# Two-layer transformer: retention, cross-attention, experts, memory attention and quantised feed-forward

A Trainium2 kernel in raw Bass, and a series of changes to it. Each change is traced through the code, then its result is given.

One program computes two transformer layers over 8 batches of 56 tokens, with a separate instruction stream for the sync, pool, scalar, tensor and vector engines. The cross-attention part streams each batch's context through two `ctxT` buffers: the tensor engine makes keys for batch b + 1 while the softmax of batch b, with its maximum subtracted, moves between PSUM, the vector, pool and scalar engines. Hardware loops cover most batches and Python calls the rest, so wait counts inside a loop are expressions in the loop register. Named semaphores order every hand-over between engines, and a `Link` object makes an engine wait for its own previous instruction. A later stage attends to the same context again with a loop over the 8 batches, using `e_ctxT`, `e_S`, `e_M` and PSUM banks 2 to 7.

## The inputs

The reference program's inputs, by name, type and shape:

~~~text
x: float32 [8, 56, 256]
ctx_2048: float32 [8, 1500, 256]
mask_BxS2_bk0: bool [8, 1500]
L0_attn_w_q: float32 [256, 256]
L0_attn_b_q: float32 [256]
L0_attn_w_k: float32 [256, 256]
L0_attn_b_k: float32 [256]
L0_attn_w_v: float32 [256, 256]
L0_attn_b_v: float32 [256]
L0_attn_w_g: float32 [256, 256]
L0_attn_b_g: float32 [256]
L0_attn_w_o: float32 [256, 256]
L0_attn_b_o: float32 [256]
L0_attn_gn_weight: float32 [256]
L0_attn_gn_bias: float32 [256]
L0_xattn_ln_w: float32 [256]
L0_xattn_ln_b: float32 [256]
L0_xattn_wq: float32 [2048, 256]
L0_xattn_wq_scale: float32 []
L0_xattn_q_in_scale: float32 [256]
L0_xattn_wqx: float32 [2048, 256]
L0_xattn_wqx_scale: float32 []
L0_xattn_qx_in_scale: float32 [256]
L0_xattn_wk: float32 [1024, 256]
L0_xattn_wk_scale: float32 []
L0_xattn_k_in_scale: float32 [256]
L0_xattn_wv: float32 [1024, 256]
L0_xattn_wv_scale: float32 []
L0_xattn_v_in_scale: float32 [256]
L0_xattn_w_kv_x: float32 [2048, 256]
L0_xattn_qln_w: float32 [128]
L0_xattn_qln_b: float32 [128]
L0_xattn_kln_w: float32 [128]
L0_xattn_kln_b: float32 [128]
L0_xattn_qxln_w: float32 [128]
L0_xattn_qxln_b: float32 [128]
L0_xattn_kxln_w: float32 [128]
L0_xattn_kxln_b: float32 [128]
L0_xattn_wproj: float32 [256, 4096]
L0_xattn_proj_w_scale: float32 []
L0_xattn_proj_in_scale: float32 []
L0_xattn_proj_smooth: float32 [4096]
L0_ffn_gate_w: float32 [8, 256]
L0_ffn_w_gate: float32 [8, 128, 256]
L0_ffn_w_up: float32 [8, 128, 256]
L0_ffn_w_down: float32 [8, 256, 128]
L0_ffn_sh_gate: float32 [256, 256]
L0_ffn_sh_up: float32 [256, 256]
L0_ffn_sh_down: float32 [256, 256]
L0_ffn_se_gate_w: float32 [1, 256]
L1_attn_W_q: float32 [256, 256]
L1_attn_W_kv: float32 [256, 256]
L1_attn_W_o: float32 [256, 256]
L1_ffn_SU_ug: float32 [256]
L1_ffn_SU_dp: float32 [1024]
L1_ffn_Wscale_ug: float32 [2048]
L1_ffn_Wscale_dp: float32 [256]
L1_ffn_W_up: float32 [1024, 256]
L1_ffn_W_gate: float32 [1024, 256]
L1_ffn_W_down: float32 [256, 1024]
~~~

## The kernel

This version passes the check below. Parts that the changes do not touch are left out, as marked.

~~~python
from contextlib import ExitStack
import numpy as np
import concourse.bass as bass
from concourse import mybir
F32 = mybir.dt.float32
BF16 = mybir.dt.bfloat16
U16 = mybir.dt.uint16
U32 = mybir.dt.uint32
U8 = mybir.dt.uint8
ALU = mybir.AluOpType
ACT = mybir.ActivationFunctionType
AX = mybir.AxisListType
P = 128
B, N, C = 8, 56, 256
TOK = B * N
CT = C // P
PAIR = 2 * N
NP = B // 2
SC = 1500
TP = 125
TT = SC // TP
D = 128
G = 8
NH = 16
HEADS0, HD0 = 8, 32
HEADS1, HD1 = 16, 16
QG = 2 * N
QB = G * QG
E, TOPK = 8, 2
ET = E + C // P
INTER = 1024
IT = INTER // P
EPS = 1e-5
# ... lines 34 to 36 left out
SCALE_D = 1.0 / float(np.sqrt(D))
CHUNK = 4
NQKX = 2 * NH + G
def column_map():
    sizes = dict(bq=2, bqs=2, bk=2, bks=2, ln_w=2, ln_b=2, s_q=2, s_k=2, s_v=2, s_qx=2,
                 qln_w=1, qln_b=1, kln_w=1, kln_b=1, qxln_w=1, qxln_b=1, kxln_w=1,
                 smooth=32, su_ug=2, su_dp=8, ws_up=8, ws_gate=8,
                 q_ws=1, qx_ws=1, k_ws=1, v_ws=1, p_in=1, p_ws=1)
    at, out = 0, {}
    for k, n in sizes.items():
        out[k] = (at, n)
        at += n
    return out, at
def const_map():
    sizes = dict(ident=P, ones=P, cos=N, sin=N, hmask=4, decay=HEADS0 * N, tri=PAIR,
                 dft_c=P, dft_n=P, idft_c=P, idft_n=P, had=P, iota=E)
    at, out = 0, {}
    for k, n in sizes.items():
        out[k] = (at, n)
        at += n
    return out, at
def constants():
    where, width = const_map()
    out = np.zeros((P, width), np.float32)
    def put(name, a):
        at, n = where[name]
        out[:a.shape[0], at:at + n] = a
# ... lines 64 to 86 left out
    put("iota", np.tile(np.arange(E), (P, 1)))
    return out
def program(nc, a, out):
    cmap, ncols = column_map()
    kmap, nconst = const_map()
    with ExitStack() as ctx:
        def place(stack):
            return lambda name, shape, dt=F32: stack.enter_context(nc.sbuf_tensor(name, shape, dt))
        class Semaphores(dict):
            def __missing__(self, name):
                self[name] = ctx.enter_context(nc.semaphore(name))
                return self[name]
        S = Semaphores()
        PS = ctx.enter_context(nc.psum_tensor("PS", [P, 8, 512], F32))
# ... lines 101 to 112 left out
        def const(name, parts=P, n=None):
            at, width = kmap[name]
            return cst[0:parts, at:at + (n or width)]
        def col(name, j=0, parts=P, n=1):
            return cols[0:parts, cmap[name][0] + j:cmap[name][0] + j + n]
        DC = dict(r_q=0, r_k=2, r_v=4, r_qx=6, r_smooth=8, q_ws2=40, k_ws2=41, qx_ws2=42, p_scale=43,
                  qx_w=44, qx_b=45, su=46, fd=48, gate64=56, half_gate64=64)
        def dcol(name, j=0, parts=P, n=1):
            return derived[0:parts, DC[name] + j:DC[name] + j + n]
        ROW_BV, ROW_BG, ROW_GNW, ROW_GNB, ROW_BO, ROW_WSDP = range(6)
        def row(j, parts=PAIR):
            return rows[0:parts, j * C:(j + 1) * C]
        def over(ap, axis, n):
            ap = ap.unsqueeze(axis)
            shape = list(ap.shape)
            shape[axis] = n
            return ap.broadcast_to(shape)
# ... lines 130 to 204 left out
        za = sh("za", [P, 2, CT, TOK])
        vT1 = sh("vT1", [P, CT, TOK])
        holo.close()
        memory = ExitStack()
        sy = place(memory)
        e_ctxn = sy("e_ctxn", [TP, TT, C]); e_ctxT = sy("e_ctxT", [P, CT, SC])
        e_S = sy("e_S", [TP, TT, N]); e_M = sy("e_M", [TP, P]); e_Z = sy("e_Z", [TP, N])
        e_mx = sy("e_mx", [N, 1]); e_diag = sy("e_diag", [N, N]); e_r = sy("e_r", [P, N])
        e_O = sy("e_O", [P, CT, TOK])
        masku = sy("masku", [TP, B, TT], U8); maskf = sy("maskf", [TP, B, TT]); maska = sy("maska", [TP, B, TT])
        mcount = sy("mcount", [TP, B]); valid = sy("valid", [P, B])
        memory.close()
        ffn = ExitStack()
        sf = place(ffn)
        wug = sf("wug", [P, CT, 2 * INTER]); wug2 = sf("wug2", [P, CT, 2 * INTER])
        wd1 = sf("wd1", [P, IT, C]); wd2 = sf("wd2", [P, IT, C])
        h2 = sf("h2", [P, IT, TOK])
        ffn.close()
        tail.close()
        RSQRTS = ("a_ln", "a_gn", "b_ln1", "b_ln2", "d_ln", "h_ln", "h_n", "e_ln", "f_ln")
        TURNS = ("a", "b", "d", "h", "e", "f")
        class Link:
            def __init__(self, eng, name):
                self.eng, self.sem, self.n, self.offset = eng, S[name], 0, 0
            def __call__(self, ins):
                self.n += 1
                ins.then_inc(self.sem, 1)
                self.eng.wait_ge(self.sem, self.n + self.offset)
        def dve_norm_stats(dve, link, src):
            for i in range(NP):
                last = dve.bn_stats(st[:, i, :], src[:, i, :])
            link(last)
            for i in range(NP):
                last = dve.bn_aggr(mv[:, i, :], st[:, i, :])
            link(last)
        def dve_newton(dve, link, parts, n, out=None):
            v, r, t = rs[0:parts, 0, 0:n], rs[0:parts, 1, 0:n], rs[0:parts, 2, 0:n]
            o = rs[0:parts, 3, 0:n] if out is None else out
            link(dve.tensor_tensor(t, r, r, ALU.mult))
            link(dve.tensor_tensor(t, t, v, ALU.mult))
            link(dve.tensor_scalar(t, t, -0.5, 1.5, ALU.mult, ALU.add))
            link(dve.tensor_tensor(o, r, t, ALU.mult))
        def act_rsqrt(act, link, name, parts, n):
            act.wait_ge(S["rsqrt_value"], RSQRTS.index(name) + 1)
            link(act.activation(rs[0:parts, 1, 0:n], rs[0:parts, 0, 0:n], ACT.Ln))
            act.activation(rs[0:parts, 1, 0:n], rs[0:parts, 1, 0:n], ACT.Exp, scale=-0.5)\
               .then_inc(S["rsqrt_estimate"], 1)
        def dve_layernorm(dve, link, name, src, dst):
            dve_norm_stats(dve, link, src)
            dve.tensor_scalar(rs[0:PAIR, 0, 0:NP], mv[:, :, 1], EPS, None, ALU.add)\
               .then_inc(S["rsqrt_value"], 1)
            dve.wait_ge(S["rsqrt_estimate"], RSQRTS.index(name) + 1)
            dve_newton(dve, link, PAIR, NP)
            for i in range(NP):
                last = dve.tensor_scalar(dst[:, i, :], src[:, i, :], mv[:, i, 0:1],
                                         rs[0:PAIR, 3, i:i + 1], ALU.subtract, ALU.mult)
            return last
        def pe_turn_rows(pe, name, src):
            pe.wait_ge(S["rows_ready"], TURNS.index(name) + 1)
            for h in range(CT):
                for i in range(NP):
                    last = pe.transpose(PS[:, h, i * PAIR:(i + 1) * PAIR], src[:, i, h * P:(h + 1) * P],
                                        ident[0:PAIR, 0:PAIR])
                last.then_inc(S["turned"], 1)
        def act_keep_turned(act, name, dst):
            for h in range(CT):
                act.wait_ge(S["turned"], CT * TURNS.index(name) + h + 1)
                act.copy(dst[:, h, :], PS[:, h, 0:TOK]).then_inc(S["kept"], 1)
        def dve_round(dve, link, src, b16, e16, work, dst, scaled=None):
            if scaled is None:
                link(dve.tensor_scalar(b16, src, FP8_MAX, -FP8_MAX, ALU.min, ALU.max))
            link(dve.tensor_scalar(e16.bitcast(U16), b16.bitcast(U16), 0x7F80, None, ALU.bitwise_and))
            link(dve.tensor_scalar(work, e16, FP8_TINY, ROUND3, ALU.max, ALU.mult))
            link(dve.tensor_tensor(src, b16, work, ALU.add))
            return dve.tensor_tensor(dst, src, work, ALU.subtract)
        block = ctx.enter_context(nc.Block())
        @block.sync
        def _(sp):
# ... lines 283 to 292 left out
            for i in range(NP):
                sp.wait_ge(S["b_heads_turned"], 10 * (i + 1))
                sp.dma_start(a["qx_d"][:, 2 * i:2 * i + 2, :], qxTi[:].rearrange("p s h n -> p s (h n)"))\
                  .then_inc(S["b_qx_stored"], 16)
            sp.wait_ge(S["c_done"], B)
            sp.dma_start(wk[:], a["wk_x"]).then_inc(S["ld_wk"], 16)
            sp.dma_start(ctxT[0][:], a["ctxT"][0]).then_inc(S["ld_ctxT_even"], 16)
            sp.dma_start(ctxn[:], a["ctxn"][0]).then_inc(S["ld_ctxn"], 16)
            sp.wait_ge(S["b_qx_stored"], 16 * NP)
            sp.dma_start(qxb[:], a["qx_d"][:, 0, :]).then_inc(S["ld_qx"], 16)
            sp.dma_start(wv[:], a["wv_x"]).then_inc(S["ld_wv"], 16)
            def loads_for_next(b, par):
                sp.wait_ge(S["m_scores"], TT * b)
                sp.dma_start(ctxT[1 - par][:], a["ctxT"][bass.ds(b + 1, 1)].rearrange("o p k t -> (o p) k t")
                             if not isinstance(b, int) else a["ctxT"][b + 1])\
                  .then_inc(S["ld_ctxT_even" if par else "ld_ctxT_odd"], 16)
                sp.wait_ge(S["m_qp_ps"], b + 1)
                sp.dma_start(qxb[:], a["qx_d"][:, bass.ds(b + 1, 1), :].rearrange("p o n -> p (o n)")
                             if not isinstance(b, int) else a["qx_d"][:, b + 1, :]).then_inc(S["ld_qx"], 16)
                sp.wait_ge(S["m_pv"], b + 1)
                sp.dma_start(ctxn[:], a["ctxn"][bass.ds(b + 1, 1)].rearrange("o p t c -> (o p) t c")
                             if not isinstance(b, int) else a["ctxn"][b + 1]).then_inc(S["ld_ctxn"], 16)
            with sp.Fori(0, NP - 1) as i:
                for par in range(2):
                    loads_for_next(2 * i + par, par)
            loads_for_next(B - 2, 0)
            sp.wait_ge(S["m_done"], B)
# ... lines 320 to 328 left out
            sp.wait_ge(S["x4_ready"], 2)
            sp.dma_start(masku[:], a["mask"]).then_inc(S["ld_mask"], 16)
            def memory_loads(b):
                sp.wait_ge(S["e_scores"], b)
                sp.dma_start(e_ctxT[:], a["ctxT"][bass.ds(b, 1)].rearrange("o p k t -> (o p) k t"))\
                  .then_inc(S["ld_e_ctxT"], 16)
                sp.wait_ge(S["e_pv"], b)
                sp.dma_start(e_ctxn[:], a["ctxn"][bass.ds(b, 1)].rearrange("o p t c -> (o p) t c"))\
                  .then_inc(S["ld_e_ctxn"], 16)
# ... lines 338 to 343 left out
        def _(pool):
            link = Link(pool, "pool_link")
            for n, (k, s) in enumerate((("q", "s_q"), ("k", "s_k"), ("qx", "s_qx"))):
                w = w_proj_x[k]
                heads = w.shape[2] // D
                pool.wait_ge(S["b_wmean"], n + 1)
                view = w[:].rearrange("p k (h d) -> p (k h) d", d=D)
                link(pool.tensor_tensor(view, view, over(wmean[:, 0:CT * heads], 2, D), ALU.subtract))
                for t in range(CT):
                    last = pool.tensor_scalar(w[:, t, :], w[:, t, :], col(s, t), None, ALU.mult)
                last.then_inc(S["b_weights"], 1)
            pool.wait_ge(S["ld_wx"], 64)
            for t in range(CT):
                last = pool.tensor_scalar(w_proj_x["v"][:, t, :], w_proj_x["v"][:, t, :], col("s_v", t),
                                          None, ALU.mult)
            last.then_inc(S["b_weights"], 1)
            pool.wait_ge(S["m_wkmean"], 1)
            view = wk[:].rearrange("p k (h d) -> p (k h) d", d=D)
            pool.tensor_tensor(view, view, over(wkmean[:], 2, D), ALU.subtract).then_inc(S["m_wk"], 1)
            POOL_LINKS = TT - 2
            def shifts_and_sums(b):
                pool.wait_ge(S["m_Mb"], b + 1)
                for t in range(TT):
                    pool.tensor_tensor(Sx[:, t, :], Sx[:, t, :], Mb[0:TP, :], ALU.subtract)\
                        .then_inc(S["m_shifted"], 1)
                pool.wait_ge(S["m_zs_ps"], b)
                for t in range(1, TT):
                    pool.wait_ge(S["m_P"], TT * b + t + 1)
                    ins = pool.tensor_tensor(Zx[:], Sx[:, 0, :] if t == 1 else Zx[:], Sx[:, t, :], ALU.add)
                    if t < TT - 1:
                        link(ins)
                    else:
                        ins.then_inc(S["m_Z"], 1)
            with pool.Fori(0, NP - 1) as i:
                n0 = link.n
                for par in range(2):
                    link.offset = i * (2 * POOL_LINKS)
                    shifts_and_sums(2 * i + par)
                assert link.n - n0 == 2 * POOL_LINKS
            link.n += (NP - 2) * 2 * POOL_LINKS
            link.offset = 0
            for b in (B - 2, B - 1):
                shifts_and_sums(b)
        @block.scalar
        def _(act):
            link = Link(act, "act_link")
            act_rsqrt(act, link, "a_ln", PAIR, NP)
            act_keep_turned(act, "a", yT_a)
            for f in range(CT):
# ... lines 393 to 458 left out
            def key_squares(b, t):
                act.wait_ge(S["m_kp_ps"], TT * b + t + 1)
                if isinstance(b, int) and b == 0 and t < 2:
                    pass
                else:
                    act.wait_ge(S["m_ksum"], TT * b + t - 1)
                act.activation(sqx[:, t % 2, :].rearrange("p (k n) -> p k n", k=2),
                               PS[0:TP, 2 * (t % 2):2 * (t % 2) + 2, :], ACT.Square).then_inc(S["m_ksq"], 1)
            def key_estimate(b):
                act.wait_ge(S["m_kvar"], b + 1)
                link(act.activation(rs[0:TP, 1, 0:TT * G], rs[0:TP, 0, 0:TT * G], ACT.Ln))
                act.activation(rs[0:TP, 1, 0:TT * G], rs[0:TP, 1, 0:TT * G], ACT.Exp, scale=-0.5)\
                   .then_inc(S["m_kest"], 1)
            def exps(b, t):
                act.wait_ge(S["m_shifted"], TT * b + t + 1)
                act.activation(Sx[:, t, :], Sx[:, t, :], ACT.Exp).then_inc(S["m_P"], 1)
            def act_sequence(b, par, has_next):
                act.wait_ge(S["m_qp_ps"], b + 1)
                for h in range(2):
                    last = act.copy(Qp[:, h, :].rearrange("p (k n) -> p k n", k=2),
                                    PS[:, 4 + 2 * h:6 + 2 * h, 0:448])
                last.then_inc(S["m_Qp"], 1)
                for t in range(4):
                    if has_next:
                        key_squares(b + 1, t)
                act.wait_ge(S["m_mb_ps"], b + 1)
                act.wait_ge(S["m_x"], b)
                act.copy(Mb[0:TP, :].rearrange("p (k n) -> p k n", k=2), PS[0:TP, 6:8, 0:448])\
                   .then_inc(S["m_Mb"], 1)
                for t in range(4, TT):
                    if has_next:
                        key_squares(b + 1, t)
                    exps(b, t - 4)
                if has_next:
                    key_estimate(b + 1)
                for t in range(TT - 4, TT):
                    exps(b, t)
                act.wait_ge(S["m_pv"], b + 1)
                for h in range(2):
                    last = act.copy(Ox[:, h, :].rearrange("p (k n) -> p k n", k=2),
                                    PS[:, 4 + 2 * h:6 + 2 * h, 0:448])
                last.then_inc(S["m_O"], 1)
                act.wait_ge(S["m_rb_ps"], b + 1)
                act.copy(Rb[:].rearrange("p (k n) -> p k n", k=2), PS[:, 2:4, 0:448])\
                   .then_inc(S["m_Rb"], 1)
            for t in range(TT):
                key_squares(0, t)
            key_estimate(0)
            ACT_LINKS = 1
            with act.Fori(0, NP - 1) as i:
                n0 = link.n
                link.offset = i * (2 * ACT_LINKS)
                for par in range(2):
                    act_sequence(2 * i + par, par, True)
                assert link.n - n0 == 2 * ACT_LINKS
            link.n += (NP - 2) * 2 * ACT_LINKS
            link.offset = 0
            act_sequence(B - 2, 0, True)
            act_sequence(B - 1, 1, False)
            for j in range(4):
                if j >= 1:
                    act.wait_ge(S["p_used"], j)
                else:
                    act.wait_ge(S["m_done"], B)
                act.copy(catf[:], catq[:, 8 * j:8 * j + 8].rearrange("p h b n -> p h (b n)"))\
# ... lines 524 to 548 left out
                last.then_inc(S["h_dft"], 1)
            for f in range(CT):
                act.wait_ge(S["h_inv_ps"], f + 1)
                act.copy(vT1[:, f, :], PS[:, f, 0:TOK]).then_inc(S["h_inv"], 1)
            act_rsqrt(act, link, "e_ln", PAIR, NP)
            act_keep_turned(act, "e", yT)
            with act.Fori(0, B) as b:
                act.wait_ge(S["e_shifted"], b + 1)
                act.activation(e_S[:], e_S[:], ACT.Exp).then_inc(S["e_exp"], 1)
            for n in range(8):
                act.wait_ge(S["f_had_ps"], n + 1)
                act.activation(wf_ug[:, n // 4, (n % 4) * 512:(n % 4) * 512 + 512], PS[:, n % 4, :],
                               ACT.Copy, scale=dcol("su", n // 4)).then_inc(S["f_wug"], 1)
            for n in range(4):
                act.wait_ge(S["f_hadd_ps"], n + 1)
                for j in range(2):
# ... lines 565 to 574 left out
        def _(pe):
# ... lines 576 to 587 left out
            for b in range(B):
                pe.wait_ge(S["a_k"], 1 if b < 4 else 2)
                for t in range(CT):
                    last = pe.matmul(PS[0:N, (2 + b) % 8, :], yT_a[:, t, b * N:(b + 1) * N], w0_vg[:, t, :],
# ... lines 592 to 595 left out
            def retention_scores(b):
                pe.wait_ge(S["a_vg"], b + 1)
                for f in range(CT):
                    last = pe.matmul(PS[0:N, (2 + b) % 8, f * 4 * N:(f + 1) * 4 * N],
                                     kT0[:, f, b * N:(b + 1) * N], qm0[:, f, :, b * N:(b + 1) * N],
                                     start=True, stop=True)
                last.then_inc(S["a_sim_ps"], 1)
            def retention_sums(b):
                pe.wait_ge(S["a_sim"], b + 1)
                for h in range(HEADS0):
                    last = pe.matmul(PS[0:N, (2 + b) % 8, h * HD0:(h + 1) * HD0],
                                     sim0[:, b % 4, h * N:(h + 1) * N], v0[:, b, h * HD0:(h + 1) * HD0],
                                     start=True, stop=True)
                last.then_inc(S["a_ret_ps"], 1)
# ... lines 610 to 622 left out
            def rows_product(name, lhsT, w, bank):
                for i in range(NP):
                    for t in range(CT):
                        last = pe.matmul(PS[0:PAIR, bank + i // 2, (i % 2) * C:(i % 2) * C + C],
                                         lhsT[:, t, i * PAIR:(i + 1) * PAIR], w[:, t, :],
                                         start=(t == 0), stop=(t == CT - 1))
                    if i % 2:
                        last.then_inc(S[name], 1)
            rows_product("a_o_ps", gT0, w0["o"], 2)
            pe_turn_rows(pe, "b", y_a)
            for i in range(NP):
# ... lines 634 to 675 left out
                for s in range(2):
# ... lines 677 to 688 left out
                    for g in range(G):
                        last = pe.transpose(PS[0:N, 5 + g // 4, (g % 4) * QG:(g % 4 + 1) * QG], sS[:, g, :],
                                            ident[0:PAIR, 0:PAIR])
                    last.then_inc(S["c_pT_ps"], 1)
                    pe.wait_ge(S["c_pT"], b + 1)
                    if b >= 1:
                        pe.wait_ge(S["c_read"], b)
                    for g in range(G):
                        last = pe.matmul(PS[:, 3 + g // 4, (g % 4) * QG:(g % 4 + 1) * QG],
                                         vS[:, s, g * D:(g + 1) * D], pT[:, g * QG:(g + 1) * QG],
                                         start=True, stop=True)
                    last.then_inc(S["c_o_ps"], 1)
            pe.wait_ge(S["m_wk"], 1)
            pe.wait_ge(S["c_read"], B)
            for j in range(4):
                for g in (2 * j, 2 * j + 1):
                    for t in range(CT):
                        last = pe.transpose(PS[:, 4 + j, (g % 2) * C + t * P:(g % 2) * C + (t + 1) * P],
                                            wk[:, t, g * D:(g + 1) * D], ident)
                last.then_inc(S["m_wkn_ps"], 1)
            def keys(b, par, t):
                if t == 0:
                    pe.wait_ge(S["ld_ctxT_odd" if par else "ld_ctxT_even"], 8 * (b - par) + 16)
                if isinstance(b, int) and b == 0:
                    if t >= 2:
                        pe.wait_ge(S["m_ksq"], t - 1)
                elif t >= 2:
                    pe.wait_ge(S["m_ksq"], TT * b + t - 1)
                else:
                    pe.wait_ge(S["m_S"], TT * b - 1 + t)
                for k in range(2):
                    for h in range(CT):
                        last = pe.matmul(PS[0:TP, 2 * (t % 2) + k, :], ctxT[par][:, h, t * TP:(t + 1) * TP],
                                         wk[:, h, k * 512:(k + 1) * 512], start=(h == 0), stop=(h == CT - 1))
                last.then_inc(S["m_kp_ps"], 1)
            def pe_sequence(b, par, has_next):
                pe.wait_ge(S["ld_qx"], 16 * b + 16)
                pe.wait_ge(S["m_O"], b)
                for g in range(G):
                    for h in range(CT):
                        last = pe.matmul(PS[:, 4 + 2 * h + g // 4, (g % 4) * QG:(g % 4 + 1) * QG],
                                         wkn[:, g, h * P:(h + 1) * P], qxb[:, g * QG:(g + 1) * QG],
                                         start=True, stop=True)
                last.then_inc(S["m_qp_ps"], 1)
                pe.wait_ge(S["m_Qp"], b + 1)
                for t in range(TT):
                    if t >= 2:
                        pe.wait_ge(S["m_S"], TT * b + t - 1)
                    elif t == 0:
                        pe.wait_ge(S["m_x"], b)
                        pe.wait_ge(S["m_ksq"], TT * b + TT - 1)
                    else:
                        pe.wait_ge(S["m_Rb"], b)
                        pe.wait_ge(S["m_ksq"], TT * b + TT)
                    for k in range(2):
                        for h in range(CT):
                            last = pe.matmul(PS[0:TP, 2 * (t % 2) + k, 0:448], ctxT[par][:, h, t * TP:(t + 1) * TP],
                                             Qp[:, h, k * 448:(k + 1) * 448], start=(h == 0), stop=(h == CT - 1))
                    last.then_inc(S["m_scores"], 1)
                if has_next:
                    keys(b + 1, 1 - par, 0)
                    keys(b + 1, 1 - par, 1)
                pe.wait_ge(S["m_M"], b + 1)
                for g in range(G):
                    last = pe.transpose(PS[0:QG, 4 + g // 4, (g % 4) * TP:(g % 4 + 1) * TP],
                                        Mx[:, g * QG:(g + 1) * QG], ident[0:TP, 0:TP])
                last.then_inc(S["m_mT_ps"], 1)
                if has_next:
                    keys(b + 1, 1 - par, 2)
                    keys(b + 1, 1 - par, 3)
                pe.wait_ge(S["m_diag"], b + 1)
                for k in range(2):
                    last = pe.matmul(PS[0:TP, 6 + k, 0:448], const("ones", QG, TP),
                                     diag[:, 4 * k:4 * k + 4, :].rearrange("p g q -> p (g q)"),
                                     start=True, stop=True)
                last.then_inc(S["m_mb_ps"], 1)
                if has_next:
# ... lines 766 to 779 left out
                for g in range(G):
                    last = pe.matmul(PS[0:QG, 0, g:g + 1], Zx[:, g * QG:(g + 1) * QG], const("ones", TP, 1),
                                     start=True, stop=True)
                last.then_inc(S["m_zs_ps"], 1)
                pe.wait_ge(S["m_diag2"], b + 1)
                for k in range(2):
                    last = pe.matmul(PS[:, 2 + k, 0:448], const("ones", QG, P),
                                     diag[:, 4 * k:4 * k + 4, :].rearrange("p g q -> p (g q)"),
                                     start=True, stop=True)
                last.then_inc(S["m_rb_ps"], 1)
                if isinstance(b, int) and b == 0:
                    pass
                pe.wait_ge(S["ld_wv"], 16)
                pe.wait_ge(S["m_O"], b + 1)
                for g in range(G):
                    for h in range(CT):
                        last = pe.matmul(PS[:, g // 4, (g % 4) * QG:(g % 4 + 1) * QG],
                                         wv[:, h, g * D:(g + 1) * D], Ox[:, h, g * QG:(g + 1) * QG],
                                         start=(h == 0), stop=(h == CT - 1))
                last.then_inc(S["m_x_ps"], 1)
            for t in range(TT):
                keys(0, 0, t)
            pe.wait_ge(S["m_wkn"], 4)
            with pe.Fori(0, NP - 1) as i:
                for par in range(2):
                    pe_sequence(2 * i + par, par, True)
            pe_sequence(B - 2, 0, True)
            pe_sequence(B - 1, 1, False)
            pe.wait_ge(S["ld_wproj"], 16)
            pe.wait_ge(S["m_done"], B)
            for j in range(4):
                pe.wait_ge(S["p_cat"], j + 1)
                for i in range(NP):
# ... lines 813 to 826 left out
            def expert_in(e):
                if e >= 2:
                    pe.wait_ge(S["d_h"], e - 1)
                for j, w in enumerate((wg, wu)):
                    for t in range(CT):
                        last = pe.matmul(PS[:, 2 * (e % 2) + j, 0:TOK], w[:, t, e * P:(e + 1) * P], yT[:, t, :],
                                         start=(t == 0), stop=(t == CT - 1))
                last.then_inc(S["d_gu_ps"], 1)
# ... lines 835 to 872 left out
            for f in range(CT):
                for i in range(NP):
                    last = pe.matmul(PS[:, 2 + f, i * PAIR:(i + 1) * PAIR], qk1[:, i, C + f * P:C + (f + 1) * P],
                                     const("tri", PAIR), start=True, stop=True)
                last.then_inc(S["h_T_ps"], 1)
            pe.wait_ge(S["h_T"], 4)
            for f in range(CT):
                for n in range(2):
                    for j, m in enumerate(("dft_c", "dft_n")):
                        last = pe.matmul(PS[:, 4 * f + 2 * n + j, 0:TOK], const(m), qkT1[:, n, f, :],
                                         start=True, stop=True)
                last.then_inc(S["h_dft_ps"], 1)
            for f in range(CT):
# ... lines 886 to 893 left out
            pe_turn_rows(pe, "e", y)
            pe.wait_ge(S["kept"], CT * (TURNS.index("e") + 1))
            pe.wait_ge(S["e_mcount"], 1)
            pe.matmul(PS[:, 2, 0:B], const("ones", TP), mcount[:], start=True, stop=True)\
              .then_inc(S["e_valid_ps"], 1)
            pe.wait_ge(S["e_valid"], 1)
            with pe.Fori(0, B) as b:
                pe.wait_ge(S["ld_e_ctxT"], 16 * b + 16)
                for t in range(TT):
                    for h in range(CT):
                        last = pe.matmul(PS[0:TP, 2 + t // 6, (t % 6) * N:(t % 6 + 1) * N],
                                         e_ctxT[:, h, t * TP:(t + 1) * TP], yT[:, h, bass.ds(b * N, N)],
                                         start=(h == 0), stop=(h == CT - 1))
                last.then_inc(S["e_scores"], 1)
                pe.wait_ge(S["e_M"], b + 1)
                pe.transpose(PS[:, 4, 0:TP], e_M[:], ident[0:TP, 0:TP]).then_inc(S["e_mT_ps"], 1)
                pe.wait_ge(S["e_diag"], b + 1)
                pe.matmul(PS[0:TP, 5, 0:N], const("ones", N, TP), e_diag[:], start=True, stop=True)\
                  .then_inc(S["e_mb_ps"], 1)
                pe.wait_ge(S["e_exp"], b + 1)
                pe.wait_ge(S["ld_e_ctxn"], 16 * b + 16)
                for h in range(CT):
                    for t in range(TT):
                        last = pe.matmul(PS[:, 6 + h, 0:N], e_ctxn[:, t, h * P:(h + 1) * P], e_S[:, t, :],
                                         start=(t == 0), stop=(t == TT - 1))
                last.then_inc(S["e_pv"], 1)
                pe.wait_ge(S["e_Z"], b + 1)
                pe.matmul(PS[:, 4, 256:256 + N], const("ones", TP), e_Z[:], start=True, stop=True)\
                  .then_inc(S["e_z_ps"], 1)
            pe.wait_ge(S["e_O"], B)
            for i in range(NP):
                for h in range(CT):
                    last = pe.transpose(PS[0:PAIR, 2 + i // 2, (i % 2) * C + h * P:(i % 2) * C + (h + 1) * P],
                                        e_O[:, h, i * PAIR:(i + 1) * PAIR], ident)
                if i % 2:
                    last.then_inc(S["e_rows_ps"], 1)
            pe.wait_ge(S["x5_ready"], 2)
            pe.wait_ge(S["f_sum"], 1)
            for n in range(8):
                if n >= 4:
                    pe.wait_ge(S["f_wug"], n - 3)
                pe.matmul(PS[:, n % 4, :], const("had"), wug[:, n // 4, (n % 4) * 512:(n % 4) * 512 + 512],
                          start=True, stop=True).then_inc(S["f_had_ps"], 1)
            pe.wait_ge(S["f_sumd"], 1)
            for n in range(4):
                pe.matmul(PS[:, 4 + n, :], const("had"), wd1[:, 2 * n:2 * n + 2, :].rearrange("p j c -> p (j c)"),
                          start=True, stop=True).then_inc(S["f_hadd_ps"], 1)
            pe.wait_ge(S["f_wug"], 8)
            pe.wait_ge(S["f_wd"], 4)
# ... lines 943 to 962 left out
        def _(dve):
            link = Link(dve, "dve_link")
            def add_rows(name, count, bank, base, dst, done):
                for j in range(2):
                    dve.wait_ge(S[name], count(j))
                    dve.tensor_tensor(dst[:, 2 * j:2 * j + 2, :],
                                      PS[0:PAIR, bank + j, :].rearrange("p (i c) -> p i c", c=C),
                                      base[:, 2 * j:2 * j + 2, :], ALU.add).then_inc(S[done], 1)
# ... lines 971 to 1106 left out
            def key_sums(b, t):
                dve.wait_ge(S["m_ksq"], TT * b + t + 1)
                dve.tensor_reduce(kss[:, t * G:(t + 1) * G], sqx[:, t % 2, :].rearrange("p (g d) -> p g d", d=D),
                                  AX.X, ALU.add).then_inc(S["m_ksum"], 1)
            def key_rstd(b, par):
                dve.wait_ge(S["m_ksum"], TT * b + TT)
                dve.tensor_scalar(rs[0:TP, 0, 0:TT * G], kss[:], 1.0 / D, EPS, ALU.mult, ALU.add)\
                   .then_inc(S["m_kvar"], 1)
                dve.wait_ge(S["m_kest"], b + 1)
                dve_newton(dve, link, TP, TT * G)
                link(dve.tensor_scalar(rstd[par][:], rs[0:TP, 3, 0:TT * G], SCALE_D, None, ALU.mult))
            def dve_sequence(b, par, has_next):
                dve.wait_ge(S["m_pv"], b)
                dve.wait_ge(S["m_Z"], b)
# ... lines 1121 to 1155 left out
                dve.wait_ge(S["m_x_ps"], b + 1)
                dve.wait_ge(S["m_Rb"], b + 1)
                dve.tensor_tensor(q1[:].rearrange("p (k n) -> p k n", k=2), PS[:, 0:2, 0:448],
                                  Rb[:].rearrange("p (k n) -> p k n", k=2), ALU.mult).then_inc(S["m_x"], 1)
                dve.wait_ge(S["m_x"], b + 1)
                by_head = q1[:].rearrange("p (h n) -> p h n", n=N)
                link(dve.tensor_tensor(by_head, by_head, over(dcol("r_smooth", NH, n=NH), 2, N), ALU.mult))
# ... lines 1163 to 1169 left out
            DVE_LINKS = (TT - 2) + 1 + 5 + 1 + 1 + 4
# ... lines 1171 to 1209 left out
            def expert_hidden(e):
                dve.wait_ge(S["d_tanh"], e + 1)
                link(dve.scalar_tensor_tensor(th1[:, e % 2, :], th1[:, e % 2, :], 1.0, PS[:, 2 * (e % 2), 0:TOK],
                                              ALU.add, ALU.mult))
                if e >= 2:
                    dve.wait_ge(S["d_out_ps"], e - 1)
                dve.scalar_tensor_tensor(h1[:, e % 2, :], th1[:, e % 2, :], 0.5, PS[:, 2 * (e % 2) + 1, 0:TOK],
                                         ALU.mult, ALU.mult).then_inc(S["d_h"], 1)
            def expert_add(slot):
                dve.wait_ge(S["d_out_ps"], slot + 1)
                for i in range(NP):
                    w = comb[:, i, slot:slot + 1] if slot < E else gate[:, i, 4:5]
                    last = dve.scalar_tensor_tensor(
                        x3[:, i, :], PS[0:PAIR, 4 + 2 * (slot % 2) + i // 2, (i % 2) * C:(i % 2) * C + C], w,
                        (x2 if slot == 0 else x3)[:, i, :], ALU.mult, ALU.add)
                last.then_inc(S["d_added"], 1)
                dve.wait_ge(S["d_added"], slot + 1)
# ... lines 1227 to 1235 left out
            link(dve.tensor_tensor(sq1[:], qk1[:], qk1[:], ALU.mult))
            link(dve.tensor_reduce(n1[:], sq1[:].rearrange("p i (h d) -> p (i h) d", d=HD1), AX.X, ALU.add))
            dve.tensor_scalar(rs[0:PAIR, 0, 0:NP * 2 * HEADS1], n1[:], float(HD1), None, ALU.mult)\
               .then_inc(S["rsqrt_value"], 1)
# ... lines 1240 to 1254 left out
                dve.wait_ge(S["h_z"], f + 1)
            add_rows("h_o_ps", lambda j: j + 1, 2, x3, x4, "x4_ready")
            dve.wait_ge(S["x4_ready"], 2)
            last = dve_layernorm(dve, link, "e_ln", x4, y)
            last.then_inc(S["rows_ready"], 1)
            dve.wait_ge(S["ld_mask"], 16)
            link(dve.memset(e_M[:], 0.0))
            link(dve.tensor_copy(maskf[:], masku[:]))
            link(dve.tensor_scalar(maska[:], maskf[:], 1.0, 1e30, ALU.subtract, ALU.mult))
            dve.tensor_reduce(mcount[:], maskf[:], AX.X, ALU.add).then_inc(S["e_mcount"], 1)
            dve.wait_ge(S["e_mcount"], 1)
            link(dve.tensor_scalar(maskf[:], maskf[:], 1.0 / float(np.sqrt(C)), None, ALU.mult))
            dve.wait_ge(S["e_valid_ps"], 1)
            dve.tensor_scalar(valid[:], PS[:, 2, 0:B], 0.5, None, ALU.is_gt).then_inc(S["e_valid"], 1)
            dve.wait_ge(S["e_valid"], 1)
            E_LINKS = 5
            with dve.Fori(0, B) as b:
                n0 = link.n
                link.offset = b * E_LINKS
                tiles = e_S[:].rearrange("p (k t) n -> p k t n", k=2)
                mk = lambda m: over(m[:, bass.ds(b, 1), :].rearrange("p o (k t) -> p (o k) t", k=2), 3, N)
                dve.wait_ge(S["e_scores"], b + 1)
                dve.wait_ge(S["e_pv"], b)
                link(dve.tensor_tensor(tiles, PS[0:TP, 2:4, 0:6 * N].rearrange("p k (t n) -> p k t n", n=N),
                                       mk(maskf), ALU.mult))
                link(dve.tensor_tensor(tiles, tiles, mk(maska), ALU.add))
                dve.tensor_reduce(e_M[:, 0:N], e_S[:].rearrange("p t n -> p n t"), AX.X, ALU.max).then_inc(S["e_M"], 1)
                dve.wait_ge(S["e_mT_ps"], b + 1)
                link(dve.tensor_reduce(e_mx[:], PS[0:N, 4, 0:TP], AX.X, ALU.max))
                dve.tensor_scalar(e_diag[:], ident[0:N, 0:N], e_mx[:], None, ALU.mult).then_inc(S["e_diag"], 1)
                dve.wait_ge(S["e_mb_ps"], b + 1)
                dve.tensor_tensor(e_S[:], e_S[:], over(PS[0:TP, 5, 0:N], 1, TT), ALU.subtract)\
                   .then_inc(S["e_shifted"], 1)
                dve.wait_ge(S["e_exp"], b + 1)
                dve.tensor_reduce(e_Z[:], e_S[:].rearrange("p t n -> p n t"), AX.X, ALU.add).then_inc(S["e_Z"], 1)
                dve.wait_ge(S["e_z_ps"], b + 1)
                link(dve.reciprocal(e_r[:], PS[:, 4, 256:256 + N]))
                link(dve.tensor_scalar(e_r[:], e_r[:], valid[:, bass.ds(b, 1)], None, ALU.mult))
                dve.wait_ge(S["e_pv"], b + 1)
                for h in range(CT):
                    last = dve.tensor_tensor(e_O[:, h, bass.ds(b * N, N)], PS[:, 6 + h, 0:N], e_r[:], ALU.mult)
                last.then_inc(S["e_O"], 1)
                dve.wait_ge(S["e_O"], b + 1)
                assert link.n - n0 == E_LINKS, link.n - n0
            link.n += (B - 1) * E_LINKS
            link.offset = 0
            add_rows("e_rows_ps", lambda j: j + 1, 2, x4, x5, "x5_ready")
            dve.wait_ge(S["x5_ready"], 2)
# ... lines 1303 to 1334 left out
def kernel(**inputs):
    import concourse.bacc as bacc
    from concourse.bass_utils import run_bass_kernel_spmd
    v = {k: np.asarray(x) for k, x in inputs.items()}
    pairs = np.arange(C).reshape(-1, 2)[:, ::-1].reshape(-1)
    def onto(w):
        return np.ascontiguousarray(w.reshape(-1, P, w.shape[-1]).transpose(1, 0, 2))
    def column(x):
        return x.reshape(-1, P).T
    def everywhere(x):
        return np.broadcast_to(x.reshape(1, 1), (P, 1))
    arrays = {
        "x": v["x"].reshape(NP, PAIR, C).transpose(1, 0, 2),
        "cst": constants(),
        "w0_q": onto(v["L0_attn_w_q"]), "w0_qs": onto(v["L0_attn_w_q"][:, pairs]),
        "w0_k": onto(v["L0_attn_w_k"]), "w0_ks": onto(v["L0_attn_w_k"][:, pairs]),
        "w0_vg": onto(np.concatenate([v["L0_attn_w_v"], v["L0_attn_w_g"]], 1)),
        "w0_o": onto(v["L0_attn_w_o"]),
        "wx_q": onto(v["L0_xattn_wq"].T), "wx_k": onto(v["L0_xattn_wk"].T),
        "wx_v": onto(v["L0_xattn_wv"].T), "wx_qx": onto(v["L0_xattn_wqx"].T),
        "wk_x": onto(v["L0_xattn_w_kv_x"][:G * D].T), "wv_x": onto(v["L0_xattn_w_kv_x"][G * D:].T),
        "ctxn": v["ctx_2048"].reshape(B, TT, TP, C).transpose(0, 2, 1, 3),
        "ctxT": v["ctx_2048"].reshape(B, SC, CT, P).transpose(0, 3, 2, 1),
        "mask": v["mask_BxS2_bk0"].reshape(B, TT, TP).transpose(2, 0, 1),
        "wproj": onto(v["L0_xattn_wproj"].T),
        "gw": onto(np.concatenate([v["L0_ffn_gate_w"], v["L0_ffn_se_gate_w"]], 0).T),
        "wg": onto(np.concatenate([v["L0_ffn_w_gate"].reshape(-1, C), v["L0_ffn_sh_gate"]], 0).T),
        "wu": onto(np.concatenate([v["L0_ffn_w_up"].reshape(-1, C), v["L0_ffn_sh_up"]], 0).T),
        "wd": onto(np.concatenate([v["L0_ffn_w_down"].transpose(0, 2, 1).reshape(-1, C), v["L0_ffn_sh_down"].T], 0)),
        "w1_qkv": onto(np.concatenate([v["L1_attn_W_q"], v["L1_attn_W_kv"]], 0).T),
        "w1_o": onto(v["L1_attn_W_o"].T),
        "wf_ug": onto(np.concatenate([v["L1_ffn_W_up"], v["L1_ffn_W_gate"]], 0).T),
        "wf_d": onto(v["L1_ffn_W_down"].T),
        "rows": np.concatenate([v[k].reshape(-1) for k in (
            "L0_attn_b_v", "L0_attn_b_g", "L0_attn_gn_weight", "L0_attn_gn_bias", "L0_attn_b_o",
            "L1_ffn_Wscale_dp")]),
# ... lines 1371 to 1392 left out
    for name, x in arrays.items():
        x = np.ascontiguousarray(x)
        sent["in_" + name] = x
        a[name] = nc.dram_tensor("in_" + name, x.shape, mybir.dt.from_np(x.dtype), kind="ExternalInput").ap()
    a["qx_d"] = nc.dram_tensor("qx_d", (P, B, NH * N), F32, kind="Internal").ap()
    out = nc.dram_tensor("result", (PAIR, NP, C), F32, kind="ExternalOutput").ap()
# ... lines 1399 to 1402 left out
~~~

## The check

Each version is built for the chip and then run in the instruction-level simulator with its race detector on. The run must end, and the outputs must be finite and agree with the reference within bounds. A version can fail by a data race (a PSUM bank conflict among them), a semaphore race, a deadlock, NaN or inf, wrong values, a read of memory that it has not written, or a refusal by the build. The simulator fills memory that was never written with NaN and refuses most reads of bytes that still belong to an earlier tile.

## Change 1, to the kernel above

This one passes the check and is taken as given; a later change starts from it.

~~~diff
--- before.py
+++ after.py
@@ -223,6 +223,8 @@
         tail.close()
         RSQRTS = ("a_ln", "a_gn", "b_ln1", "b_ln2", "d_ln", "h_ln", "h_n", "e_ln", "f_ln")
         TURNS = ("a", "b", "d", "h", "e", "f")
+        def one(b, n):
+            return slice(b * n, (b + 1) * n) if isinstance(b, int) else bass.ds(b * n, n)
         class Link:
             def __init__(self, eng, name):
                 self.eng, self.sem, self.n, self.offset = eng, S[name], 0, 0
@@ -230,6 +232,9 @@
                 self.n += 1
                 ins.then_inc(self.sem, 1)
                 self.eng.wait_ge(self.sem, self.n + self.offset)
+        def wait(eng, name, n):
+            if not isinstance(n, int) or n > 0:
+                eng.wait_ge(S[name], n)
         def dve_norm_stats(dve, link, src):
             for i in range(NP):
                 last = dve.bn_stats(st[:, i, :], src[:, i, :])
~~~

## Change 2, on top of change 1

~~~diff
--- before.py
+++ after.py
@@ -379,16 +379,16 @@
                         link(ins)
                     else:
                         ins.then_inc(S["m_Z"], 1)
+            shifts_and_sums(0)
             with pool.Fori(0, NP - 1) as i:
                 n0 = link.n
-                for par in range(2):
-                    link.offset = i * (2 * POOL_LINKS)
-                    shifts_and_sums(2 * i + par)
+                link.offset = i * (2 * POOL_LINKS)
+                shifts_and_sums(2 * i + 1)
+                shifts_and_sums(2 * i + 2)
                 assert link.n - n0 == 2 * POOL_LINKS
             link.n += (NP - 2) * 2 * POOL_LINKS
             link.offset = 0
-            for b in (B - 2, B - 1):
-                shifts_and_sums(b)
+            shifts_and_sums(B - 1)
         @block.scalar
         def _(act):
             link = Link(act, "act_link")
@@ -487,7 +487,7 @@
                     if has_next:
                         key_squares(b + 1, t)
                 act.wait_ge(S["m_mb_ps"], b + 1)
-                act.wait_ge(S["m_x"], b)
+                wait(act, "m_x", b)
                 act.copy(Mb[0:TP, :].rearrange("p (k n) -> p k n", k=2), PS[0:TP, 6:8, 0:448])\
                    .then_inc(S["m_Mb"], 1)
                 for t in range(4, TT):
@@ -510,15 +510,15 @@
                 key_squares(0, t)
             key_estimate(0)
             ACT_LINKS = 1
+            act_sequence(0, 0, True)
             with act.Fori(0, NP - 1) as i:
                 n0 = link.n
                 link.offset = i * (2 * ACT_LINKS)
-                for par in range(2):
-                    act_sequence(2 * i + par, par, True)
+                act_sequence(2 * i + 1, 1, True)
+                act_sequence(2 * i + 2, 0, True)
                 assert link.n - n0 == 2 * ACT_LINKS
             link.n += (NP - 2) * 2 * ACT_LINKS
             link.offset = 0
-            act_sequence(B - 2, 0, True)
             act_sequence(B - 1, 1, False)
             for j in range(4):
                 if j >= 1:
@@ -557,9 +557,12 @@
                 act.copy(vT1[:, f, :], PS[:, f, 0:TOK]).then_inc(S["h_inv"], 1)
             act_rsqrt(act, link, "e_ln", PAIR, NP)
             act_keep_turned(act, "e", yT)
-            with act.Fori(0, B) as b:
+            def memory_exp(b):
                 act.wait_ge(S["e_shifted"], b + 1)
                 act.activation(e_S[:], e_S[:], ACT.Exp).then_inc(S["e_exp"], 1)
+            memory_exp(0)
+            with act.Fori(1, B) as b:
+                memory_exp(b)
             for n in range(8):
                 act.wait_ge(S["f_had_ps"], n + 1)
                 act.activation(wf_ug[:, n // 4, (n % 4) * 512:(n % 4) * 512 + 512], PS[:, n % 4, :],
@@ -728,7 +731,7 @@
                 last.then_inc(S["m_kp_ps"], 1)
             def pe_sequence(b, par, has_next):
                 pe.wait_ge(S["ld_qx"], 16 * b + 16)
-                pe.wait_ge(S["m_O"], b)
+                wait(pe, "m_O", b)
                 for g in range(G):
                     for h in range(CT):
                         last = pe.matmul(PS[:, 4 + 2 * h + g // 4, (g % 4) * QG:(g % 4 + 1) * QG],
@@ -740,10 +743,10 @@
                     if t >= 2:
                         pe.wait_ge(S["m_S"], TT * b + t - 1)
                     elif t == 0:
-                        pe.wait_ge(S["m_x"], b)
+                        wait(pe, "m_x", b)
                         pe.wait_ge(S["m_ksq"], TT * b + TT - 1)
                     else:
-                        pe.wait_ge(S["m_Rb"], b)
+                        wait(pe, "m_Rb", b)
                         pe.wait_ge(S["m_ksq"], TT * b + TT)
                     for k in range(2):
                         for h in range(CT):
@@ -805,10 +808,10 @@
             for t in range(TT):
                 keys(0, 0, t)
             pe.wait_ge(S["m_wkn"], 4)
+            pe_sequence(0, 0, True)
             with pe.Fori(0, NP - 1) as i:
-                for par in range(2):
-                    pe_sequence(2 * i + par, par, True)
-            pe_sequence(B - 2, 0, True)
+                pe_sequence(2 * i + 1, 1, True)
+                pe_sequence(2 * i + 2, 0, True)
             pe_sequence(B - 1, 1, False)
             pe.wait_ge(S["ld_wproj"], 16)
             pe.wait_ge(S["m_done"], B)
@@ -902,7 +905,7 @@
             pe.matmul(PS[:, 2, 0:B], const("ones", TP), mcount[:], start=True, stop=True)\
               .then_inc(S["e_valid_ps"], 1)
             pe.wait_ge(S["e_valid"], 1)
-            with pe.Fori(0, B) as b:
+            def pe_memory(b):
                 pe.wait_ge(S["ld_e_ctxT"], 16 * b + 16)
                 for t in range(TT):
                     for h in range(CT):
~~~

The change peels batch 0 off the pool, scalar and tensor loops, moves some waits to `wait`, splits the memory exponential into `memory_exp`, and turns the tensor engine's memory loop header into `def pe_memory(b)`. Two things are to be checked: whether the body of `pe_memory` is issued once for every b below B, and whether `link.n` and `link.offset` match the pool and scalar link counts in every iteration.

The tensor block passes `pe.wait_ge(S["e_valid"], 1)` and meets `def pe_memory(b):`, whose body holds `last.then_inc(S["e_scores"], 1)`. The diff introduces that name and its added lines only define it; an unchanged line would have had nothing to call. The body is therefore issued 0 times, not 8.

PE goes on to `pe.wait_ge(S["e_O"], B)` and needs 8. `e_O` rises at the end of each vector iteration, and the one for b = 0 stands at `dve.wait_ge(S["e_scores"], b + 1)`, needing 1 with the count at 0. `memory_exp(0)` needs `e_shifted` at 1 from that same iteration, and SP's `sp.wait_ge(S["e_scores"], b)` needs 1 for b = 1. PE waits for the vector engine, which waits for scores that PE never issues.

Each `shifts_and_sums` makes 10 links: 10 peeled, 3 trips of 20, 10 at the end, 80 in all, against 10 + 20 traced, 40 added and 10 traced. The scalar side has 1 + 6 against 3 traced and 4 added. The links match; the memory stage deadlocks.

Verdict: it deadlocks.

Result: the version deadlocked.

~~~text
DeadlockException: Deadlock detected!
simulate(): machine quiescent with 22 timeline(s) still parked — deadlock:
  The program has branches, so an instruction said to be still to come may never run.
  Core 0: SP is stuck at I-5553 (FusedRegOps, just before kernel.py:338): e_scores (Sem126) is 0 and must be >= 1. Nothing found on this core adds to it.
  Core 0:
~~~

## Change 3, to the kernel above

~~~diff
--- before.py
+++ after.py
@@ -208,7 +208,7 @@
         memory = ExitStack()
         sy = place(memory)
         e_ctxn = sy("e_ctxn", [TP, TT, C]); e_ctxT = sy("e_ctxT", [P, CT, SC])
-        e_S = sy("e_S", [TP, TT, N]); e_M = sy("e_M", [TP, P]); e_Z = sy("e_Z", [TP, N])
+        e_S = sy("e_S", [TP, TT, N]); e_M = sy("e_M", [TP, N]); e_Z = sy("e_Z", [TP, N])
         e_mx = sy("e_mx", [N, 1]); e_diag = sy("e_diag", [N, N]); e_r = sy("e_r", [P, N])
         e_O = sy("e_O", [P, CT, TOK])
         masku = sy("masku", [TP, B, TT], U8); maskf = sy("maskf", [TP, B, TT]); maska = sy("maska", [TP, B, TT])
@@ -296,7 +296,7 @@
                   .then_inc(S["b_qx_stored"], 16)
             sp.wait_ge(S["c_done"], B)
             sp.dma_start(wk[:], a["wk_x"]).then_inc(S["ld_wk"], 16)
-            sp.dma_start(ctxT[0][:], a["ctxT"][0]).then_inc(S["ld_ctxT_even"], 16)
+            sp.dma_start(ctxT[0][:], a["ctxT"][0]).then_inc(S["ld_ctxT"], 16)
             sp.dma_start(ctxn[:], a["ctxn"][0]).then_inc(S["ld_ctxn"], 16)
             sp.wait_ge(S["b_qx_stored"], 16 * NP)
             sp.dma_start(qxb[:], a["qx_d"][:, 0, :]).then_inc(S["ld_qx"], 16)
@@ -304,8 +304,7 @@
             def loads_for_next(b, par):
                 sp.wait_ge(S["m_scores"], TT * b)
                 sp.dma_start(ctxT[1 - par][:], a["ctxT"][bass.ds(b + 1, 1)].rearrange("o p k t -> (o p) k t")
-                             if not isinstance(b, int) else a["ctxT"][b + 1])\
-                  .then_inc(S["ld_ctxT_even" if par else "ld_ctxT_odd"], 16)
+                             if not isinstance(b, int) else a["ctxT"][b + 1]).then_inc(S["ld_ctxT"], 16)
                 sp.wait_ge(S["m_qp_ps"], b + 1)
                 sp.dma_start(qxb[:], a["qx_d"][:, bass.ds(b + 1, 1), :].rearrange("p o n -> p (o n)")
                              if not isinstance(b, int) else a["qx_d"][:, b + 1, :]).then_inc(S["ld_qx"], 16)
@@ -708,7 +707,7 @@
                 last.then_inc(S["m_wkn_ps"], 1)
             def keys(b, par, t):
                 if t == 0:
-                    pe.wait_ge(S["ld_ctxT_odd" if par else "ld_ctxT_even"], 8 * (b - par) + 16)
+                    pe.wait_ge(S["ld_ctxT"], 16 * b + 16)
                 if isinstance(b, int) and b == 0:
                     if t >= 2:
                         pe.wait_ge(S["m_ksq"], t - 1)
@@ -906,7 +905,7 @@
                                          start=(h == 0), stop=(h == CT - 1))
                 last.then_inc(S["e_scores"], 1)
                 pe.wait_ge(S["e_M"], b + 1)
-                pe.transpose(PS[:, 4, 0:TP], e_M[:], ident[0:TP, 0:TP]).then_inc(S["e_mT_ps"], 1)
+                pe.transpose(PS[0:N, 4, 0:TP], e_M[:], ident[0:TP, 0:TP]).then_inc(S["e_mT_ps"], 1)
                 pe.wait_ge(S["e_diag"], b + 1)
                 pe.matmul(PS[0:TP, 5, 0:N], const("ones", N, TP), e_diag[:], start=True, stop=True)\
                   .then_inc(S["e_mb_ps"], 1)
@@ -1258,7 +1257,6 @@
             last = dve_layernorm(dve, link, "e_ln", x4, y)
             last.then_inc(S["rows_ready"], 1)
             dve.wait_ge(S["ld_mask"], 16)
-            link(dve.memset(e_M[:], 0.0))
             link(dve.tensor_copy(maskf[:], masku[:]))
             link(dve.tensor_scalar(maska[:], maskf[:], 1.0, 1e30, ALU.subtract, ALU.mult))
             dve.tensor_reduce(mcount[:], maskf[:], AX.X, ALU.add).then_inc(S["e_mcount"], 1)
@@ -1278,7 +1276,7 @@
                 link(dve.tensor_tensor(tiles, PS[0:TP, 2:4, 0:6 * N].rearrange("p k (t n) -> p k t n", n=N),
                                        mk(maskf), ALU.mult))
                 link(dve.tensor_tensor(tiles, tiles, mk(maska), ALU.add))
-                dve.tensor_reduce(e_M[:, 0:N], e_S[:].rearrange("p t n -> p n t"), AX.X, ALU.max).then_inc(S["e_M"], 1)
+                dve.tensor_reduce(e_M[:], e_S[:].rearrange("p t n -> p n t"), AX.X, ALU.max).then_inc(S["e_M"], 1)
                 dve.wait_ge(S["e_mT_ps"], b + 1)
                 link(dve.tensor_reduce(e_mx[:], PS[0:N, 4, 0:TP], AX.X, ALU.max))
                 dve.tensor_scalar(e_diag[:], ident[0:N, 0:N], e_mx[:], None, ALU.mult).then_inc(S["e_diag"], 1)
@@ -1355,7 +1353,7 @@
         "wk_x": onto(v["L0_xattn_w_kv_x"][:G * D].T), "wv_x": onto(v["L0_xattn_w_kv_x"][G * D:].T),
         "ctxn": v["ctx_2048"].reshape(B, TT, TP, C).transpose(0, 2, 1, 3),
         "ctxT": v["ctx_2048"].reshape(B, SC, CT, P).transpose(0, 3, 2, 1),
-        "mask": v["mask_BxS2_bk0"].reshape(B, TT, TP).transpose(2, 0, 1),
+        "mask": v["mask_BxS2_bk0"].view(np.uint8).reshape(B, TT, TP).transpose(2, 0, 1),
         "wproj": onto(v["L0_xattn_wproj"].T),
         "gw": onto(np.concatenate([v["L0_ffn_gate_w"], v["L0_ffn_se_gate_w"]], 0).T),
         "wg": onto(np.concatenate([v["L0_ffn_w_gate"].reshape(-1, C), v["L0_ffn_sh_gate"]], 0).T),
~~~

The change counts all `ctxT` loads on one semaphore, `ld_ctxT`, narrows `e_M` to N columns without its memset, and passes the mask as uint8. Two things are to be checked: whether `ld_ctxT` at `16 * b + 16` implies that batch b's load into `ctxT[par]` has fully landed, and whether every later read of `e_M` and PSUM bank 4 stays within what was written.

SP issues `sp.dma_start(ctxT[0][:], a["ctxT"][0])`, which adds 16 to `ld_ctxT`. Before the next `ctxT` load it waits on `b_qx_stored` and, in `loads_for_next` with b = 0, on `sp.wait_ge(S["m_scores"], TT * b)`, a wait for 0. Neither covers the first load, so the load into `ctxT[1]` can start while the first is in flight, and it adds 16 to the same semaphore.

PE's `keys(0, 0, 0)` waits for `16 * b + 16` = 16 and then reads `ctxT[0]`. The Trainium skill's page on DMA states that a load's engines finish independently and post their increments one by one, and that two loads in flight on one semaphore can fill each other's count. Eight increments from each make 16 with part of `ctxT[0]` missing. The wait cannot tell the loads apart, so it is a semaphore race, and a chip could read stale context.

`dve.tensor_reduce(e_M[:], ...)` fills all 125 by 56 elements. The transpose writes `PS[0:N, 4, 0:TP]`, exactly what `e_mx` reduces, and columns 256 to 311 have their own matmul behind `e_z_ps`. That place holds.

Verdict: it fails with a semaphore race.

Result: the version failed with a semaphore race.

~~~text
SemaphoreRace: PE (I-2257) waits for semaphore $111 ld_ctxT >= 16, which can be met by SP (I-76) (incremented it to 16) and also by SP (I-97) (incremented it to 32): on hardware the wait may pass after either.
~~~

## Change 4, to the kernel above

~~~diff
--- before.py
+++ after.py
@@ -505,15 +505,15 @@
                 key_squares(0, t)
             key_estimate(0)
             ACT_LINKS = 1
+            act_sequence(0, 0, True)
             with act.Fori(0, NP - 1) as i:
                 n0 = link.n
                 link.offset = i * (2 * ACT_LINKS)
-                for par in range(2):
-                    act_sequence(2 * i + par, par, True)
+                act_sequence(2 * i + 1, 1, True)
+                act_sequence(2 * i + 2, 0, True)
                 assert link.n - n0 == 2 * ACT_LINKS
             link.n += (NP - 2) * 2 * ACT_LINKS
             link.offset = 0
-            act_sequence(B - 2, 0, True)
             act_sequence(B - 1, 1, False)
             for j in range(4):
                 if j >= 1:
~~~

The change peels batch 0 off the scalar engine's loop, which now runs batches `2 * i + 1` and `2 * i + 2`, and leaves the other engines' loops as they were. Two things are to be checked: whether `act_link` waits match its increments across the peeled call, loop and last batch, and whether `act_sequence(0, 0, True)` is legal and correctly ordered with its `m_x` wait at constant 0.

`act_sequence` makes one link, in `key_estimate(b + 1)`, and only when `has_next` is true. Let k be `link.n` after `key_estimate(0)`. The peeled call waits for k + 1. The loop body is traced once with k + 2 and k + 3, and `link.offset` adds 0, 2 and 4 over its 3 trips, giving k + 2 to k + 7. Adding `(NP - 2) * 2 * ACT_LINKS` = 4 leaves `link.n` at k + 7, and batch 7 makes no link. Seven increments meet seven consecutive counts.

The batches run as 0, then (1, 2), (3, 4), (5, 6), then 7, the former order, and the body never uses `par`. For b = 0, `act.wait_ge(S["m_x"], b)` asks for 0, which a count that only rises always meets; the loop's first trip asked the same through a register. No earlier batch's use of `Mb` needs protecting there, and `m_mb_ps` at 1 still orders the read of banks 6 and 7. `key_squares(1, t)` takes the `m_ksum` branch with 11 + t, as the register form did. The other engines see the same increments in the same order.

Verdict: it passes the check.

Result: the version passed the check.
